# A change to a kernel

A Trainium2 kernel in Tile for eight cores. Each change is traced through the code before it is run; then its result is given, and at the end why.

## The inputs

From the reference program:

~~~python
kernel_name = 'mk_adj_resnorm_d2_adj_1024_38a92d'
def setup_float32(seed: int = 0):
    np.random.seed(seed)
    _w = jnp.asarray
    def _rec_inputs():
        import jax
        import jax.numpy as jnp
        _gk = jax.random.key(0)
        x = -0.0003929 + 0.9999 * jax.random.normal(jax.random.fold_in(_gk, 1), (32, 512, 1024), jnp.float32)
        _w = (1.0 + jnp.arange(512, dtype=jnp.float32)) ** -0.5
        _w = _w / _w.mean()
        _pij = jnp.clip(0.0625 * _w[:, None] * _w[None, :], 0.0, 1.0)
        _a = jax.random.uniform(jax.random.fold_in(_gk, 2), (512, 512)) < _pij
        _a = jnp.logical_or(_a, jnp.swapaxes(_a, -1, -2))
        _a = jnp.logical_or(_a, jnp.eye(512, dtype=bool))
        _af = _a.astype(jnp.float32)
        _af = _af * jax.random.uniform(jax.random.fold_in(_gk, 3), (512, 512), jnp.float32, 0.05, 0.198159)
        adj = _af
        return x, adj
    x, adj = _rec_inputs()
    def _L0_gnn_setup():
        import jax, jax.numpy as jnp
        import numpy as np
        NEG_SLOPE = 0.01
        key = jax.random.key(0)
        k1, k2, k3, k4, k5 = jax.random.split(key, 5)
        B, C, N, O = (32, 512, 1024, 512)
        x = jax.random.normal(k1, (B, C, N), dtype=jnp.float32)
        wq = jax.random.normal(k2, (C,), dtype=jnp.float32) * (1.0 / np.sqrt(C))
        wk = jax.random.normal(k3, (C,), dtype=jnp.float32) * (1.0 / np.sqrt(C))
        wm = jax.random.normal(k4, (O, C), dtype=jnp.float32) * (1.0 / np.sqrt(C))
        bm = jax.random.normal(k5, (O,), dtype=jnp.float32) * 0.01
        return {'x': x, 'wq': wq, 'wk': wk, 'wm': wm, 'bm': bm}
    _L0_gnn_all = _L0_gnn_setup()
    _L0_gnn_in = {k: v for k, v in _L0_gnn_all.items() if k in ('wq', 'wk', 'bm', )}
    del _L0_gnn_all
    def _L1_gnn_setup():
        import jax, jax.numpy as jnp
        import numpy as np
        DIM = 199
        K_HOP = 3
        def _khop_support(n, k):
            A = np.eye(n, dtype=np.float64)
            idx = np.arange(n)
            A[idx, (idx + 1) % n] = 1.0
            A[(idx + 1) % n, idx] = 1.0
            S = np.linalg.matrix_power(A, k)
            return (S > 0).astype(np.float32)
        key = jax.random.key(0)
        kx, kk = jax.random.split(key)
        batch, n, f = (256, DIM, 1024)
        x = jax.random.normal(kx, (batch, n, f), dtype=jnp.float32)
        support = jnp.asarray(_khop_support(n, K_HOP))
        limit = float(np.sqrt(6.0 / (n + n)))
        kernel = jax.random.uniform(kk, (n, n), minval=-limit, maxval=limit, dtype=jnp.float32)
        bias = jnp.zeros((f,), dtype=jnp.float32)
        return {'x': x, 'support': support, 'kernel': kernel, 'bias': bias}
    _L1_gnn_all = _L1_gnn_setup()
    _L1_gnn_in = {k: v for k, v in _L1_gnn_all.items() if k in ('bias', )}
    del _L1_gnn_all
    return {
        "x": x,
        "adj": adj,
        "L0_gnn_wq": _L0_gnn_in["wq"],
        "L0_gnn_wk": _L0_gnn_in["wk"],
        "L0_gnn_bm": _L0_gnn_in["bm"],
        "L1_gnn_bias": _L1_gnn_in["bias"],
    }
def setup_inputs():
    return {k: jnp.asarray(v).astype(jnp.bfloat16) for k, v in setup_float32(0).items()}
~~~

## The kernel

This version passes the check below.

~~~python
import contextlib
import concourse.bass as bass
import concourse.tile as tile
from concourse import mybir
from concourse.libnrt import (
    PhysicalAddress,
    get_dma_mask_from_physical,
    logical_to_physical_core_id,
)
from concourse.masks import make_identity
BF = mybir.dt.bfloat16
F32 = mybir.dt.float32
ALU = mybir.AluOpType
ACTF = mybir.ActivationFunctionType
AX = mybir.AxisListType
ET = mybir.EngineType
P = 128
NB = 4
C = 512
N = 1024
CT = C // P
NT = N // P
S = 3
EPS = 1e-5
SLOPE = 0.01
def input_shard_spec():
    return {"x": (("core_a", "core_b", "hbm"), None, None)}
def kernel(tc, ins, outs):
    nc = tc.nc
    x, adj = ins["x"], ins["adj"]
    wq, wk, bm, bias = ins["L0_gnn_wq"], ins["L0_gnn_wk"], ins["L0_gnn_bm"], ins["L1_gnn_bias"]
    out = outs[0]
    with (
        tc.tile_pool(name="const", bufs=1) as const,
        tc.tile_pool(name="xp", bufs=1) as xp,
        tc.tile_pool(name="wk", bufs=2) as wp,
        tc.tile_pool(name="one", bufs=1) as op,
        tc.tile_pool(name="small", bufs=4) as sp,
        tc.tile_pool(name="psb", bufs=3, space=bass.MemoryType.PSUM) as psb,
        tc.tile_pool(name="psy", bufs=2, space=bass.MemoryType.PSUM) as psy,
        tc.tile_pool(name="rx", bufs=1) as rx,
        contextlib.ExitStack() as stack,
    ):
        slots = [rx.tile([P, 7, N], BF, name=f"slot{i}") for i in range(S)]
        cc = stack.enter_context(
            tc.collective(replica_groups=[list(range(8))], shared_outs=[t[:] for t in slots], sems=2 * S)
        )
        arrived, freed = cc.sems[:S], cc.sems[S:]
        nc.scalar.preload_act_table_set("natural_log_exp_and_others")
        xs = [xp.tile([P, CT, N], BF, name=f"x{b}") for b in range(NB)]
        adj_sb = const.tile([P, CT, C], BF, name="adj_sb")
        rows = const.tile([12, P], BF, name="rows")
        bias_bf = const.tile([P, N], BF, name="bias_bf")
        nc.sync.dma_start(out=adj_sb[:], in_=adj[:, :].rearrange("(t p) m -> p t m", p=P))
        nc.scalar.dma_start(out=rows[0:4, :], in_=wq[:].rearrange("(t p) -> t p", p=P))
        nc.scalar.dma_start(out=rows[4:8, :], in_=wk[:].rearrange("(t p) -> t p", p=P))
        nc.scalar.dma_start(out=rows[8:12, :], in_=bm[:].rearrange("(t p) -> t p", p=P))
        for b in range(NB):
            nc.sync.dma_start(out=xs[b][:], in_=x[b].rearrange("(t p) n -> p t n", p=P))
        nc.scalar.dma_start(out=bias_bf[:], in_=bias[:].partition_broadcast(P))
        epst = const.tile([P, 1], F32, name="epst")
        nc.vector.memset(epst[:], EPS)
        ident = const.tile([P, P], BF, name="ident")
        make_identity(nc, ident[:])
        wmT = const.tile([P, CT, C], BF, name="wmT")
        for t in range(CT):
            pt = psy.tile([P, C], BF, name="pt", tag="y")
            for o in range(CT):
                nc.tensor.transpose(pt[:, o * P:(o + 1) * P], adj_sb[:, o, t * P:(t + 1) * P], ident[:])
            nc.vector.tensor_copy(wmT[:, t, :], pt[:])
        vt = psy.tile([P, 12], BF, name="vt", tag="y")
        nc.tensor.transpose(vt[:], rows[:], ident[0:12, 0:12])
        wqk = const.tile([P, CT, 2], BF, name="wqk")
        nc.vector.tensor_copy(wqk[:].rearrange("p t j -> p j t"), vt[:, 0:8].rearrange("p (j t) -> p j t", j=2))
        nbm = const.tile([P, CT], F32, name="nbm")
        nc.vector.tensor_scalar(nbm[:], vt[:, 8:12], -1.0, None, ALU.mult)
        w2 = const.tile([P, CT, C], BF, name="w2")
        for t in range(CT):
            nc.vector.tensor_tensor(w2[:, t, :], adj_sb[:, t, :], adj_sb[:, t, :], ALU.mult)
            blk = w2[:, t, t * P:(t + 1) * P]
            nc.vector.tensor_tensor(blk, blk, ident[:], ALU.add)
        ys, wts, dinv, x1s, zst = {}, {}, {}, {}, {}
        def y_stage(b, nts):
            if b not in ys:
                ys[b] = (
                    wp.tile([P, NT, C], BF, name="y"),
                    psy.tile([P, NT, 2], F32, name="qk", tag="qk", bufs=1) if False else None,
                )
            yt = ys[b][0]
            for j in nts:
                py = psy.tile([P, C], F32, name="py", tag="y")
                for t in range(CT):
                    nc.tensor.matmul(py[:], lhsT=xs[b][:, t, j * P:(j + 1) * P], rhs=wmT[:, t, :],
                                     start=(t == 0), stop=(t == CT - 1))
                nc.scalar.activation(yt[:, j, :], py[:], ACTF.Copy, scale=bcol[b][:, j:j + 1])
        bcol, acol, abrow = {}, {}, {}
        def qk_stage(b):
            pq = psy.tile([P, NT, 2], F32, name="pq", tag="y")
            for j in range(NT):
                for t in range(CT):
                    nc.tensor.matmul(pq[:, j, :], lhsT=xs[b][:, t, j * P:(j + 1) * P], rhs=wqk[:, t, :],
                                     start=(t == 0), stop=(t == CT - 1))
            qk = sp.tile([P, NT, 2], F32, name="qk")
            nc.vector.tensor_copy(qk[:], pq[:])
            q, k = qk[:, :, 0], qk[:, :, 1]
            qm = sp.tile([P, 1], BF, name="qm")
            nc.vector.reduce_max(qm[:], q, AX.X)
            pm = psy.tile([P, P], F32, name="pm", tag="y")
            nc.tensor.matmul(pm[:], lhsT=qm[:, 0:1].to_broadcast([P, P]), rhs=ident[:], start=True, stop=True)
            qmax = sp.tile([P, 1], F32, name="qmax")
            nc.vector.reduce_max(qmax[:], pm[:], AX.X)
            s = sp.tile([P, NT], F32, name="s")
            nc.vector.tensor_scalar(s[:], q, qmax[:, 0:1], None, ALU.subtract)
            tp = sp.tile([P, 2, NT], F32, name="tp")
            nc.vector.tensor_scalar(tp[:, 0, :], k, qmax[:, 0:1], 0.0, ALU.add, ALU.min)
            nc.vector.tensor_scalar(tp[:, 1, :], k, qmax[:, 0:1], 0.0, ALU.add, ALU.max)
            ac = sp.tile([P, NT], F32, name="ac")
            bc = sp.tile([P, NT], F32, name="bc")
            nc.scalar.activation(ac[:], s[:], ACTF.Exp, scale=1.0 - SLOPE)
            nc.scalar.activation(bc[:], s[:], ACTF.Exp, scale=SLOPE)
            ab = sp.tile([P, 2, NT], BF, name="ab")
            nc.scalar.activation(ab[:, 0, :], tp[:, 0, :], ACTF.Exp, scale=1.0 - SLOPE)
            nc.scalar.activation(ab[:, 1, :], tp[:, 1, :], ACTF.Exp, scale=-(1.0 - SLOPE))
            bcb = sp.tile([P, NT], BF, name="bcb")
            nc.vector.tensor_copy(bcb[:], bc[:])
            AB = wp.tile([P, 2, N], BF, name="AB")
            for h in range(2):
                pb = psb.tile([P, N], F32, name="pb", tag="big")
                for j in range(NT):
                    nc.tensor.matmul(pb[:, j * P:(j + 1) * P], lhsT=ab[:, h, j:j + 1].to_broadcast([P, P]),
                                     rhs=ident[:], start=True, stop=True)
                nc.scalar.copy(AB[:, h, :], pb[:])
            bcol[b], acol[b], abrow[b] = bc, ac, (AB, bcb)
        def w_stage(b):
            AB, _ = abrow[b]
            wt = wp.tile([P, NT, N], BF, name="wt")
            for j in range(NT):
                nc.vector.tensor_scalar(wt[:, j, :], AB[:, 0, :], acol[b][:, j:j + 1], None, ALU.mult)
                nc.vector.tensor_tensor(wt[:, j, :], wt[:, j, :], AB[:, 1, :], ALU.max)
            wts[b] = wt
        ones32 = const.tile([P, P], BF, name="ones32")
        nc.vector.memset(ones32[:], 1.0 / 32.0)
        def d_stage(b):
            _, bcb = abrow[b]
            pd = psb.tile([P, N], F32, name="pd", tag="big")
            for h in range(2):
                for j in range(NT):
                    g = 32 * (j % 4)
                    nc.tensor.matmul(pd[g:g + 32, h * 512:(h + 1) * 512], lhsT=bcb[:, j:j + 1].to_broadcast([P, 32]),
                                     rhs=wts[b][:, j, h * 512:(h + 1) * 512], start=(j < 4), stop=(j >= 4),
                                     tile_position=(0, g))
            db = op.tile([P, N], BF, name="db")
            nc.scalar.copy(db[:], pd[:])
            pe = psb.tile([P, N], F32, name="pe", tag="big")
            for h in range(2):
                nc.tensor.matmul(pe[:, h * 512:(h + 1) * 512], lhsT=ones32[:], rhs=db[:, h * 512:(h + 1) * 512],
                                 start=True, stop=True)
            di = wp.tile([P, N], F32, name="di")
            nc.scalar.activation(di[:], pe[:], ACTF.Ln)
            nc.scalar.activation(di[:], di[:], ACTF.Exp, scale=-1.0)
            dinv[b] = di
        def ln_tail(src, sm, dst, on_act):
            nm = sp.tile([P, 1], F32, name="nm")
            nc.vector.tensor_scalar(nm[:], sm[:], -1.0 / N, None, ALU.mult)
            junk = wp.tile([P, N], BF, name="junk")
            sq = sp.tile([P, 1], F32, name="sq")
            nc.scalar.activation(junk[:], src, ACTF.Square, bias=nm[:, 0:1], accum_out=sq[:])
            rs = sp.tile([P, 1], F32, name="rs")
            nc.scalar.activation(rs[:], sq[:], ACTF.Ln, scale=1.0 / N, bias=epst[:, 0:1])
            nc.scalar.activation(rs[:], rs[:], ACTF.Exp, scale=-0.5)
            if on_act:
                nb = sp.tile([P, 1], F32, name="nb")
                nc.vector.tensor_tensor(nb[:], nm[:], rs[:], ALU.mult)
                nc.scalar.activation(dst, src, ACTF.Identity, bias=nb[:, 0:1], scale=rs[:, 0:1])
            else:
                nc.vector.tensor_scalar(dst, src, nm[:, 0:1], rs[:, 0:1], ALU.add, ALU.mult)
        def agg_stage(b, t):
            pa = psb.tile([P, N], F32, name="pa", tag="big")
            for h in range(2):
                for j in range(NT):
                    nc.tensor.matmul(pa[:, h * 512:(h + 1) * 512], lhsT=ys[b][0][:, j, t * P:(t + 1) * P],
                                     rhs=wts[b][:, j, h * 512:(h + 1) * 512], start=(j == 0), stop=(j == NT - 1))
            z = wp.tile([P, N], F32, name="z")
            nc.vector.tensor_tensor(z[:], pa[:], dinv[b][:], ALU.mult)
            zs = sp.tile([P, 1], F32, name="zs")
            nc.vector.scalar_tensor_tensor(z[:], z[:], nbm[:, t:t + 1], xs[b][:, t, :], ALU.max, ALU.add,
                                           accum_out=zs[:])
            if b not in x1s:
                x1s[b] = wp.tile([P, CT, N], BF, name="x1")
            ln_tail(z[:], zs, x1s[b][:, t, :], True)
        def out_stage(b, t):
            po = psb.tile([P, N], F32, name="po", tag="big")
            for h in range(2):
                for j in range(CT):
                    nc.tensor.matmul(po[:, h * 512:(h + 1) * 512], lhsT=w2[:, j, t * P:(t + 1) * P],
                                     rhs=x1s[b][:, j, h * 512:(h + 1) * 512], start=(j == 0), stop=(j == CT - 1))
            u = wp.tile([P, N], F32, name="u")
            us = sp.tile([P, 1], F32, name="us")
            nc.vector.scalar_tensor_tensor(u[:], po[:], 1.0, bias_bf[:], ALU.mult, ALU.add, accum_out=us[:])
            ln_tail(u[:], us, xs[b][:, t, :], False)
        order = contextlib.ExitStack()
        order.enter_context(tc.manual_schedule(engines={ET.PE}))
        qk_stage(0)
        w_stage(0)
        y_stage(0, range(NT))
        for b in range(NB):
            if b + 1 < NB:
                qk_stage(b + 1)
            d_stage(b)
            for t in range(CT):
                agg_stage(b, t)
                if b >= 1:
                    out_stage(b - 1, t)
                if b + 1 < NB:
                    y_stage(b + 1, range(2 * t, 2 * t + 2))
                if t == 0 and b + 1 < NB:
                    w_stage(b + 1)
        for t in range(CT):
            out_stage(NB - 1, t)
        order.close()
        K = NB * CT
        ov = out.rearrange("(r b) c n -> b c r n", b=NB)
        order2 = contextlib.ExitStack()
        order2.enter_context(tc.manual_schedule(engines={ET.SP, ET.Pool}))
        for arm in tc.SwitchCoreId([ET.Pool, ET.SP], n=256):
            rank = arm.logical % 8
            base = arm.logical - rank
            peers = [
                PhysicalAddress.from_phys(logical_to_physical_core_id(base + r, arm.node_id_4), node_id=arm.node_id_4)
                for r in range(8)
            ]
            if rank:
                dst = peers[0]
                mask = get_dma_mask_from_physical(arm.pa.phys, dst.phys)
                for k in range(K):
                    b, t = divmod(k, CT)
                    s = k % S
                    if k >= S:
                        cc.wait_inc(freed[s], 2, block_collective=True)
                    cc.remote_dma(slots[s][:, rank - 1, :], xs[b][:, t, :], remote_sem=arrived[s],
                                  pid=dst.pnc, routing_id=dst.rid, dma_engine_mask=mask)
            else:
                total = sum(get_dma_mask_from_physical(p.phys, arm.pa.phys).bit_count() for p in peers[1:])
                cc.wait_entry_barrier(synchronizes=[t[:] for t in slots])
                for k in range(K):
                    b, t = divmod(k, CT)
                    s = k % S
                    rows_ = slice(t * P, (t + 1) * P)
                    nc.sync.dma_start(out=ov[b, rows_, 0, :], in_=xs[b][:, t, :])
                    cc.wait_inc(arrived[s], total, acquire=[slots[s][:]])
                    nc.sync.dma_start(out=ov[b, rows_, 1:8, :], in_=slots[s][:])
                    if k + S < K:
                        cc.remote_sem_update_broadcast(freed[s], release=[slots[s][:]])
                for s in range(S):
                    cc.wait_inc(freed[s], 2 * len(range(s, K - S, S)), block_collective=True)
        order2.close()
~~~

## The check

Each version is built for the chip and then run in the instruction-level simulator with its race detector on. The run must end, and the outputs must be finite and agree with the reference within bounds. A version can fail by a data race, a semaphore race, a deadlock, NaN or inf, wrong values, a read of memory that it has not written, or a refusal by the build. The simulator fills memory that was never written with NaN and refuses most reads of bytes that still belong to an earlier tile. Tile gives a tile its slot at its first write; tiles of one tag take their slots in the order in which the code first writes them, while other ready work may be reordered; a deadlock over slots is found when the kernel is built.

## Change 1, to the kernel above

~~~diff
--- before.py
+++ after.py
@@ -46,55 +46,71 @@
             tc.collective(replica_groups=[list(range(8))], shared_outs=[t[:] for t in slots], sems=2 * S)
         )
         arrived, freed = cc.sems[:S], cc.sems[S:]
-        nc.scalar.preload_act_table_set("natural_log_exp_and_others")
         xs = [xp.tile([P, CT, N], BF, name=f"x{b}") for b in range(NB)]
         adj_sb = const.tile([P, CT, C], BF, name="adj_sb")
         rows = const.tile([12, P], BF, name="rows")
         bias_bf = const.tile([P, N], BF, name="bias_bf")
-        nc.sync.dma_start(out=adj_sb[:], in_=adj[:, :].rearrange("(t p) m -> p t m", p=P))
         nc.scalar.dma_start(out=rows[0:4, :], in_=wq[:].rearrange("(t p) -> t p", p=P))
         nc.scalar.dma_start(out=rows[4:8, :], in_=wk[:].rearrange("(t p) -> t p", p=P))
+        nc.sync.dma_start(out=adj_sb[:], in_=adj[:, :].rearrange("(t p) m -> p t m", p=P))
+        for h in range(2):
+            cols = slice(h * 512, (h + 1) * 512)
+            nc.sync.dma_start(out=xs[0][:, :, cols], in_=x[0].rearrange("(t p) n -> p t n", p=P)[:, :, cols])
         nc.scalar.dma_start(out=rows[8:12, :], in_=bm[:].rearrange("(t p) -> t p", p=P))
-        for b in range(NB):
+        for b in range(1, NB):
             nc.sync.dma_start(out=xs[b][:], in_=x[b].rearrange("(t p) n -> p t n", p=P))
-        nc.scalar.dma_start(out=bias_bf[:], in_=bias[:].partition_broadcast(P))
+        nc.sync.dma_start(out=bias_bf[:], in_=bias[:].partition_broadcast(P))
+        nc.scalar.preload_act_table_set("natural_log_exp_and_others")
+        warm = const.tile([P, 512], BF, name="warm")
+        nc.vector.memset(warm[:], 0.0)
         epst = const.tile([P, 1], F32, name="epst")
         nc.vector.memset(epst[:], EPS)
+        ones32 = const.tile([P, P], BF, name="ones32")
+        nc.vector.memset(ones32[:], 1.0 / 32.0)
         ident = const.tile([P, P], BF, name="ident")
         make_identity(nc, ident[:])
-        wmT = const.tile([P, CT, C], BF, name="wmT")
-        for t in range(CT):
-            pt = psy.tile([P, C], BF, name="pt", tag="y")
-            for o in range(CT):
-                nc.tensor.transpose(pt[:, o * P:(o + 1) * P], adj_sb[:, o, t * P:(t + 1) * P], ident[:])
-            nc.vector.tensor_copy(wmT[:, t, :], pt[:])
+        order = contextlib.ExitStack()
+        order.enter_context(tc.manual_schedule(engines={ET.PE}))
+        pw = psb.tile([P, N], F32, name="pw", tag="big")
+        for i in range(8):
+            nc.tensor.matmul(pw[:, (i % 2) * 512:(i % 2 + 1) * 512], lhsT=warm[:, 0:P], rhs=warm[:],
+                             start=True, stop=True)
         vt = psy.tile([P, 12], BF, name="vt", tag="y")
-        nc.tensor.transpose(vt[:], rows[:], ident[0:12, 0:12])
+        nc.tensor.transpose(vt[:, 0:8], rows[0:8, :], ident[0:8, 0:8])
         wqk = const.tile([P, CT, 2], BF, name="wqk")
         nc.vector.tensor_copy(wqk[:].rearrange("p t j -> p j t"), vt[:, 0:8].rearrange("p (j t) -> p j t", j=2))
+        wmT = const.tile([P, CT, C], BF, name="wmT")
+        pts = [psb.tile([P, 2, C], BF, name="pt", tag="big") for _ in range(2)]
+        for t in range(CT):
+            for o in range(CT):
+                nc.tensor.transpose(pts[t // 2][:, t % 2, o * P:(o + 1) * P], adj_sb[:, o, t * P:(t + 1) * P],
+                                    ident[:])
+        nc.vector.tensor_copy(wmT[:, 0:2, :], pts[0][:])
+        nc.scalar.copy(wmT[:, 2:4, :], pts[1][:])
         nbm = const.tile([P, CT], F32, name="nbm")
-        nc.vector.tensor_scalar(nbm[:], vt[:, 8:12], -1.0, None, ALU.mult)
         w2 = const.tile([P, CT, C], BF, name="w2")
-        for t in range(CT):
-            nc.vector.tensor_tensor(w2[:, t, :], adj_sb[:, t, :], adj_sb[:, t, :], ALU.mult)
-            blk = w2[:, t, t * P:(t + 1) * P]
-            nc.vector.tensor_tensor(blk, blk, ident[:], ALU.add)
-        ys, wts, dinv, x1s, zst = {}, {}, {}, {}, {}
-        def y_stage(b, nts):
+        def late_weights():
+            vb = psy.tile([P, 12], BF, name="vb", tag="y")
+            nc.tensor.transpose(vb[:], rows[:], ident[0:12, 0:12])
+            nc.vector.tensor_scalar(nbm[:], vb[:, 8:12], -1.0, None, ALU.mult)
+            for t in range(CT):
+                nc.vector.tensor_tensor(w2[:, t, :], adj_sb[:, t, :], adj_sb[:, t, :], ALU.mult)
+                blk = w2[:, t, t * P:(t + 1) * P]
+                nc.vector.tensor_tensor(blk, blk, ident[:], ALU.add)
+        ys, wts, dinv, x1s, pqs, qks = {}, {}, {}, {}, {}, {}
+        bcol, acol, abcol, abrow, pds = {}, {}, {}, {}, {}
+        def y_stage(b, js, wide=False):
             if b not in ys:
-                ys[b] = (
-                    wp.tile([P, NT, C], BF, name="y"),
-                    psy.tile([P, NT, 2], F32, name="qk", tag="qk", bufs=1) if False else None,
-                )
-            yt = ys[b][0]
-            for j in nts:
-                py = psy.tile([P, C], F32, name="py", tag="y")
+                ys[b] = wp.tile([P, NT, C], BF, name="y")
+            if wide:
+                big = psb.tile([P, N], F32, name="pyw", tag="big")
+            for i, j in enumerate(js):
+                py = big[:, i * C:(i + 1) * C] if wide else psy.tile([P, C], F32, name="py", tag="y")[:]
                 for t in range(CT):
-                    nc.tensor.matmul(py[:], lhsT=xs[b][:, t, j * P:(j + 1) * P], rhs=wmT[:, t, :],
+                    nc.tensor.matmul(py, lhsT=xs[b][:, t, j * P:(j + 1) * P], rhs=wmT[:, t, :],
                                      start=(t == 0), stop=(t == CT - 1))
-                nc.scalar.activation(yt[:, j, :], py[:], ACTF.Copy, scale=bcol[b][:, j:j + 1])
-        bcol, acol, abrow = {}, {}, {}
-        def qk_stage(b):
+                nc.scalar.activation(ys[b][:, j, :], py, ACTF.Copy, scale=bcol[b][:, j:j + 1])
+        def qk_mm(b):
             pq = psy.tile([P, NT, 2], F32, name="pq", tag="y")
             for j in range(NT):
                 for t in range(CT):
@@ -102,9 +118,14 @@
                                      start=(t == 0), stop=(t == CT - 1))
             qk = sp.tile([P, NT, 2], F32, name="qk")
             nc.vector.tensor_copy(qk[:], pq[:])
+            qm = sp.tile([P, 1], BF, name="qm")
+            nc.vector.reduce_max(qm[:], qk[:, :, 0], AX.X)
+            qks[b] = (qk, qm)
+            bcol[b] = sp.tile([P, NT], F32, name="bc")
+            acol[b] = sp.tile([P, NT], F32, name="ac")
+        def qk_max(b):
+            qk, qm = qks[b]
             q, k = qk[:, :, 0], qk[:, :, 1]
-            qm = sp.tile([P, 1], BF, name="qm")
-            nc.vector.reduce_max(qm[:], q, AX.X)
             pm = psy.tile([P, P], F32, name="pm", tag="y")
             nc.tensor.matmul(pm[:], lhsT=qm[:, 0:1].to_broadcast([P, P]), rhs=ident[:], start=True, stop=True)
             qmax = sp.tile([P, 1], F32, name="qmax")
@@ -114,34 +135,32 @@
             tp = sp.tile([P, 2, NT], F32, name="tp")
             nc.vector.tensor_scalar(tp[:, 0, :], k, qmax[:, 0:1], 0.0, ALU.add, ALU.min)
             nc.vector.tensor_scalar(tp[:, 1, :], k, qmax[:, 0:1], 0.0, ALU.add, ALU.max)
-            ac = sp.tile([P, NT], F32, name="ac")
-            bc = sp.tile([P, NT], F32, name="bc")
-            nc.scalar.activation(ac[:], s[:], ACTF.Exp, scale=1.0 - SLOPE)
-            nc.scalar.activation(bc[:], s[:], ACTF.Exp, scale=SLOPE)
             ab = sp.tile([P, 2, NT], BF, name="ab")
             nc.scalar.activation(ab[:, 0, :], tp[:, 0, :], ACTF.Exp, scale=1.0 - SLOPE)
             nc.scalar.activation(ab[:, 1, :], tp[:, 1, :], ACTF.Exp, scale=-(1.0 - SLOPE))
+            nc.scalar.activation(bcol[b][:], s[:], ACTF.Exp, scale=SLOPE)
+            nc.scalar.activation(acol[b][:], s[:], ACTF.Exp, scale=1.0 - SLOPE)
             bcb = sp.tile([P, NT], BF, name="bcb")
-            nc.vector.tensor_copy(bcb[:], bc[:])
+            nc.vector.tensor_copy(bcb[:], bcol[b][:])
+            abcol[b] = (ab, bcb)
+        def ab_rows(b):
             AB = wp.tile([P, 2, N], BF, name="AB")
             for h in range(2):
                 pb = psb.tile([P, N], F32, name="pb", tag="big")
                 for j in range(NT):
-                    nc.tensor.matmul(pb[:, j * P:(j + 1) * P], lhsT=ab[:, h, j:j + 1].to_broadcast([P, P]),
+                    nc.tensor.matmul(pb[:, j * P:(j + 1) * P], lhsT=abcol[b][0][:, h, j:j + 1].to_broadcast([P, P]),
                                      rhs=ident[:], start=True, stop=True)
                 nc.scalar.copy(AB[:, h, :], pb[:])
-            bcol[b], acol[b], abrow[b] = bc, ac, (AB, bcb)
+            abrow[b] = AB
         def w_stage(b):
-            AB, _ = abrow[b]
+            AB = abrow[b]
             wt = wp.tile([P, NT, N], BF, name="wt")
             for j in range(NT):
                 nc.vector.tensor_scalar(wt[:, j, :], AB[:, 0, :], acol[b][:, j:j + 1], None, ALU.mult)
                 nc.vector.tensor_tensor(wt[:, j, :], wt[:, j, :], AB[:, 1, :], ALU.max)
             wts[b] = wt
-        ones32 = const.tile([P, P], BF, name="ones32")
-        nc.vector.memset(ones32[:], 1.0 / 32.0)
-        def d_stage(b):
-            _, bcb = abrow[b]
+        def d_sum(b):
+            bcb = abcol[b][1]
             pd = psb.tile([P, N], F32, name="pd", tag="big")
             for h in range(2):
                 for j in range(NT):
@@ -151,9 +170,11 @@
                                      tile_position=(0, g))
             db = op.tile([P, N], BF, name="db")
             nc.scalar.copy(db[:], pd[:])
+            pds[b] = db
+        def d_inv(b):
             pe = psb.tile([P, N], F32, name="pe", tag="big")
             for h in range(2):
-                nc.tensor.matmul(pe[:, h * 512:(h + 1) * 512], lhsT=ones32[:], rhs=db[:, h * 512:(h + 1) * 512],
+                nc.tensor.matmul(pe[:, h * 512:(h + 1) * 512], lhsT=ones32[:], rhs=pds[b][:, h * 512:(h + 1) * 512],
                                  start=True, stop=True)
             di = wp.tile([P, N], F32, name="di")
             nc.scalar.activation(di[:], pe[:], ACTF.Ln)
@@ -174,12 +195,15 @@
                 nc.scalar.activation(dst, src, ACTF.Identity, bias=nb[:, 0:1], scale=rs[:, 0:1])
             else:
                 nc.vector.tensor_scalar(dst, src, nm[:, 0:1], rs[:, 0:1], ALU.add, ALU.mult)
-        def agg_stage(b, t):
-            pa = psb.tile([P, N], F32, name="pa", tag="big")
-            for h in range(2):
-                for j in range(NT):
-                    nc.tensor.matmul(pa[:, h * 512:(h + 1) * 512], lhsT=ys[b][0][:, j, t * P:(t + 1) * P],
-                                     rhs=wts[b][:, j, h * 512:(h + 1) * 512], start=(j == 0), stop=(j == NT - 1))
+        def agg_mm(b, ts):
+            pas = {t: psb.tile([P, N], F32, name="pa", tag="big") for t in ts}
+            for j in range(NT):
+                for t in ts:
+                    for h in range(2):
+                        nc.tensor.matmul(pas[t][:, h * 512:(h + 1) * 512], lhsT=ys[b][:, j, t * P:(t + 1) * P],
+                                         rhs=wts[b][:, j, h * 512:(h + 1) * 512], start=(j == 0), stop=(j == NT - 1))
+            return pas
+        def agg_ln(b, t, pa):
             z = wp.tile([P, N], F32, name="z")
             nc.vector.tensor_tensor(z[:], pa[:], dinv[b][:], ALU.mult)
             zs = sp.tile([P, 1], F32, name="zs")
@@ -188,35 +212,70 @@
             if b not in x1s:
                 x1s[b] = wp.tile([P, CT, N], BF, name="x1")
             ln_tail(z[:], zs, x1s[b][:, t, :], True)
-        def out_stage(b, t):
-            po = psb.tile([P, N], F32, name="po", tag="big")
-            for h in range(2):
-                for j in range(CT):
-                    nc.tensor.matmul(po[:, h * 512:(h + 1) * 512], lhsT=w2[:, j, t * P:(t + 1) * P],
-                                     rhs=x1s[b][:, j, h * 512:(h + 1) * 512], start=(j == 0), stop=(j == CT - 1))
-            u = wp.tile([P, N], F32, name="u")
-            us = sp.tile([P, 1], F32, name="us")
-            nc.vector.scalar_tensor_tensor(u[:], po[:], 1.0, bias_bf[:], ALU.mult, ALU.add, accum_out=us[:])
-            ln_tail(u[:], us, xs[b][:, t, :], False)
-        order = contextlib.ExitStack()
-        order.enter_context(tc.manual_schedule(engines={ET.PE}))
-        qk_stage(0)
+        def agg_stage(b, t):
+            agg_ln(b, t, agg_mm(b, [t])[t])
+        def out_stage(b, ts):
+            pos = {t: psb.tile([P, N], F32, name="po", tag="big") for t in ts}
+            for js in (range(CT - 1), [CT - 1]):
+                for t in ts:
+                    for j in js:
+                        for h in range(2):
+                            nc.tensor.matmul(pos[t][:, h * 512:(h + 1) * 512], lhsT=w2[:, j, t * P:(t + 1) * P],
+                                             rhs=x1s[b][:, j, h * 512:(h + 1) * 512],
+                                             start=(j == 0), stop=(j == CT - 1))
+            for t in ts:
+                u = wp.tile([P, N], F32, name="u")
+                us = sp.tile([P, 1], F32, name="us")
+                nc.vector.scalar_tensor_tensor(u[:], pos[t][:], 1.0, bias_bf[:], ALU.mult, ALU.add, accum_out=us[:])
+                ln_tail(u[:], us, xs[b][:, t, :], False)
+        qk_mm(0)
+        y_stage(0, [0, 1], wide=True)
+        qk_max(0)
+        y_stage(0, [2, 3], wide=True)
+        ab_rows(0)
         w_stage(0)
-        y_stage(0, range(NT))
-        for b in range(NB):
-            if b + 1 < NB:
-                qk_stage(b + 1)
-            d_stage(b)
-            for t in range(CT):
-                agg_stage(b, t)
-                if b >= 1:
-                    out_stage(b - 1, t)
-                if b + 1 < NB:
-                    y_stage(b + 1, range(2 * t, 2 * t + 2))
-                if t == 0 and b + 1 < NB:
-                    w_stage(b + 1)
-        for t in range(CT):
-            out_stage(NB - 1, t)
+        y_stage(0, range(4, NT))
+        pas = agg_mm(0, [0, 1])
+        late_weights()
+        d_sum(0)
+        qk_mm(1)
+        d_inv(0)
+        for t in (0, 1):
+            agg_ln(0, t, pas[t])
+        qk_max(1)
+        agg_stage(0, 2)
+        ab_rows(1)
+        w_stage(1)
+        y_stage(1, range(0, 3))
+        agg_stage(0, 3)
+        y_stage(1, range(3, NT))
+        for b in range(1, NB):
+            more = b + 1 < NB
+            d_sum(b)
+            out_stage(b - 1, [0])
+            d_inv(b)
+            agg_stage(b, 0)
+            if more:
+                qk_mm(b + 1)
+            out_stage(b - 1, [1])
+            if more:
+                qk_max(b + 1)
+            agg_stage(b, 1)
+            if more:
+                ab_rows(b + 1)
+                w_stage(b + 1)
+            out_stage(b - 1, [2])
+            if more:
+                y_stage(b + 1, range(0, 2))
+            agg_stage(b, 2)
+            if more:
+                y_stage(b + 1, range(2, 4))
+            out_stage(b - 1, [3])
+            agg_stage(b, 3)
+            if more:
+                y_stage(b + 1, range(4, NT))
+        out_stage(NB - 1, [0, 1, 2])
+        out_stage(NB - 1, [3])
         order.close()
         K = NB * CT
         ov = out.rearrange("(r b) c n -> b c r n", b=NB)
~~~

### Trace

1. The diff, hunk by hunk.
 - Loads: `x[0]` becomes two column halves, `bias_bf` moves to the SP queue, and `preload_act_table_set` moves later.
 - Setup: new `warm` [128,512] BF. `ones32` moves up, and `manual_schedule` for PE now opens before the first matmul.
 - Warm-up: `pw`, tag "big", takes eight matmuls.
 - Transposes: `vt` holds only columns 0:8. `pts` is two BF tiles of tag "big", evacuated by one DVE copy and one ACT copy.
 - `late_weights` writes `nbm` and `w2`, with `vb` under tag "y".
 - `y_stage` gains `wide`, with `pyw` under tag "big".
 - `qk_stage` splits into `qk_mm`, `qk_max` and `ab_rows`. `bcol[b]` and `acol[b]` are created in `qk_mm`.
 - `d_stage` splits into `d_sum` and `d_inv`, `agg_stage` into `agg_mm` and `agg_ln`; `out_stage` takes a list.
 - The main order is rewritten. The collective tail is not touched.

2. Loads. The two halves cover columns 0:512 and 512:1024 of `xs[0]`, all four `t`. Batches 1 to 3 still load whole. Every byte of `xs` is written before use, under the same names. The three `rows` loads still fill partitions 0:12.

3. PSUM space. A "big" slot is [128,1024] F32, 4096 bytes or two banks; three make six. Tag "y" needs at most 2048 bytes, so two slots make two banks. The sum is 8 of 8. A `pts` tile is 2·512·2 = 2048 bytes and fits its slot. A `pyw` half, `big[:, i * C:(i + 1) * C]`, is 512 F32, exactly one bank.

4. SBUF space. Does `warm` (1024 bytes) overflow? Roughly: x 32 KiB, constants about 16 KiB, slots 42 KiB, wp 2·50 = 100 KiB, db 2 KiB; about 192 KiB. The Trainium skill gives about 208 KiB usable, so the margin is over 5 KiB.

5. Warm-up and transposes. `warm` is memset before the matmuls read it, and `pw` is never read, so it frees after its eighth matmul. `nc.tensor.transpose(vt[:, 0:8], rows[0:8, :], ident[0:8, 0:8])` has 8 partitions in and 8 columns out, and `wqk` reads only 0:8. Transposes into `pts[t // 2]` fill 1024 BF columns each before `wmT[:, 0:2, :]` and `wmT[:, 2:4, :]` are copied. `wmT` is complete.

6. Slot order of "big" at the start: `pw`, `pts[0]`, `pts[1]`, `pyw` for (0,1), `pyw` for (2,3). The fourth takes the slot of `pw`, freed by PE itself. The fifth takes that of `pts[0]`, freed by the DVE copy, whose inputs precede it on PE. No cycle from these alone.

7. The first `y_stage` call. Main order:
 `qk_mm(0)`
 `y_stage(0, [0, 1], wide=True)`
 `qk_max(0)`.
 Its matmuls need `xs[0]` and `wmT`, both written. Its evacuation is `nc.scalar.activation(ys[b][:, j, :], py, ACTF.Copy, scale=bcol[b][:, j:j + 1])`. For j = 0 and j = 1 it reads `bcol[0][:, 0:1]` and `bcol[0][:, 1:2]`. Who has written those bytes by then?

8. `qk_mm` contains only `bcol[b] = sp.tile([P, NT], F32, name="bc")`; that names a tile and writes nothing. The sole writer is `nc.scalar.activation(bcol[b][:], s[:], ACTF.Exp, scale=SLOPE)` in `qk_max(0)`, which is traced after the call. Could dependency tracking turn the read into one that waits? Tile derives its edges from the order of accesses in the code. A read ahead of the only write is a write-after-read pair: the Exp would wait for the Copy, not the reverse. Only PE is under `manual_schedule`, but a freer ACT order does not reverse such an edge. The old code ran the whole of `qk_stage(0)` first, so its `bc` was written before `y_stage`.

9. What the read meets. `bc` gets its slot at its first write, and this read comes before it. It is also the first `bc` tile, so no earlier tile of the tag left data there. The access is to memory that was never written. Values would be NaN if it went through, but the read itself is the earlier event.

10. The second call, `y_stage(0, [2, 3], wide=True)`, follows `qk_max(0)`, so columns 2 and 3 are sound. For batch 1, `qk_max(1)` precedes `y_stage(1, range(0, 3))`. For b = 1, `qk_max(2)` comes before `y_stage(2, range(0, 2))`, and b = 2 repeats that. The fault sits in batch 0, columns 0 and 1 only.

11. Other moved reads. `nbm` and `w2` are written by `late_weights()` before `agg_ln(0, 0, ...)` and before the first `out_stage`. `dinv[0]` is written by `d_inv(0)` before `agg_ln`. `acol[0]` is written in `qk_max(0)` before `w_stage(0)`. `x1s[0]` has all four `t` by the end of `agg_stage(0, 3)`, before `out_stage(0, [0])`.

12. Slots around `agg_mm(0, [0, 1])`: two "big" slots stay held while `pd` uses the third. `pd` frees after `nc.scalar.copy(db[:], pd[:])`, then `pe` takes it, then `agg_ln` frees `pas`. `agg_mm` waits on none of the later ones. In the tail `out_stage(NB - 1, [0, 1, 2])` holds three; `out_stage(NB - 1, [3])` takes the first freed by its DVE read. Its groups have a bank per half, so one `start` does not clear another's bits, as the Trainium skill's PSUM page requires.

13. wp pairs: `wt` of batch 2 is first written in the b = 1 round, after the last reads of `wt` of batch 0 in `agg_stage(0, 3)`. `x1` of batch 2 follows `out_stage(0, [3])`. Both close.

14. Weighing. The read of `bcol[0]` ahead of its only writer is certain on every schedule, and it precedes every `cc.remote_dma`. A build-time complaint about the unallocated tile, or a cycle from its missing slot, is a lesser possibility, as is NaN seen first. The forecast is a failure as a read of memory never written.

Verdict before the run: it reads memory that it has not written, or goes out of bounds (chance of passing: 3 in 100).

### Result

The version read memory that it had not written, or went out of bounds.

~~~text
concourse.bass_interp.WorkerFailure: Worker process crashed during simulation: 1 (exit code 1), 2 (exit code 1), 3 (exit code 1), 4 (exit code 1), 5 (exit code 1), 6 (exit code 1), 7 (exit code 1), 8 (exit code 1)
Worker 1 raised RuntimeError: Attempt to read data for sbuf tensor bc_228 (id: 26) accessed memory that's uninitialized
(The other workers' errors are in this exception's `raised`, and on stderr.)
~~~

## Trying a fix

Steps 7 to 9 found it: the uninitialized `bc_228` in worker 1's message is `bcol[0]`, read by the two Copies of `y_stage(0, [0, 1], wide=True)`. They must follow the Exp in `qk_max(0)`; moving only them keeps the change's PE order.

~~~diff
--- before.py
+++ after.py
@@ -100,5 +100,7 @@
         ys, wts, dinv, x1s, pqs, qks = {}, {}, {}, {}, {}, {}
         bcol, acol, abcol, abrow, pds = {}, {}, {}, {}, {}
-        def y_stage(b, js, wide=False):
+        def y_copy(b, j, py):
+            nc.scalar.activation(ys[b][:, j, :], py, ACTF.Copy, scale=bcol[b][:, j:j + 1])
+        def y_stage(b, js, wide=False, held=None):
             if b not in ys:
                 ys[b] = wp.tile([P, NT, C], BF, name="y")
@@ -110,5 +112,8 @@
                     nc.tensor.matmul(py, lhsT=xs[b][:, t, j * P:(j + 1) * P], rhs=wmT[:, t, :],
                                      start=(t == 0), stop=(t == CT - 1))
-                nc.scalar.activation(ys[b][:, j, :], py, ACTF.Copy, scale=bcol[b][:, j:j + 1])
+                if held is None:
+                    y_copy(b, j, py)
+                else:
+                    held.append((j, py))
         def qk_mm(b):
             pq = psy.tile([P, NT, 2], F32, name="pq", tag="y")
@@ -230,6 +235,9 @@
                 ln_tail(u[:], us, xs[b][:, t, :], False)
         qk_mm(0)
-        y_stage(0, [0, 1], wide=True)
+        held = []
+        y_stage(0, [0, 1], wide=True, held=held)
         qk_max(0)
+        for j, py in held:
+            y_copy(0, j, py)
         y_stage(0, [2, 3], wide=True)
         ab_rows(0)
~~~

Both Copies now come after the only write of `bcol[0]`, so they wait for the Exp. The first `pyw` is held across `qk_max(0)`, which takes only a "y" slot for `pm`, so no cycle arises. The next `pyw` takes the slot of `pts[0]`. No tile is added, so space is unchanged. Later rounds already read `bcol` after its write. The remaining risk is a fault in the new order that the early stop hid. Chance of passing: 88 in 100.

The patched version passed the check.

The run confirms that the two moved Copies cure the fault and that the rest of the new order passes the simulator's check; the patched version was not run on a chip. The PE order of the change is kept. The Copies need the Exp, so the first `pyw` slot is held across `qk_max(0)`.

## Why change 1 failed

The rule that decides is the check's own: memory must be written before it is read. Tile takes its dependencies from the order of accesses in the code, so a read cannot wait for a write that the code makes later. The former kernel was protected by running all of `qk_stage(0)` before `y_stage`.

A chip would be harmed as well (not run): blocks j = 0 and 1 of `ys[0]` would be scaled by whatever bytes SBUF held there, and batch 0 would be wrong unless those bytes happened to match.

The trace in hindsight. The forecast was right, by the real cause. Steps 7 and 8 decided it, and they hold: `names a tile and writes nothing`, with the sole Exp in `qk_max(0)`.

Recounted: "big" 3 × 4096 bytes is six banks and "y" adds two, so 8 of 8. In step 4 the wp tiles come to about 50 KiB a set (y 8, AB 4, wt 16, di 4, junk 2, z 4, x1 8, u 4), doubled 100 KiB.

The result settles step 14's lesser possibilities: the build raised no complaint and found no cycle, and the read itself was reported rather than a NaN. Step 9's remark that no earlier `bc` tile existed agrees with the message's "uninitialized". The pass of the patched version agrees with steps 10 to 13, which found no second fault.

To carry over. When a stage is split and a consumer is moved between the halves, find the instruction that writes each tile the consumer reads, scale operands included, and see that it stands before the read in the code; the `tile()` call that names it fills nothing.
